# A change to a kernel

A Trainium2 kernel in Tile for eight cores. Each change is traced through the code before it is run; then its result is given, and at the end why.

## The inputs

From the reference program:

~~~python
kernel_name = 'mk_seq_postln_d1_jaxref_r4_fa5f1f'
~~~

The reference program's inputs, by name, type and shape, before any split over the cores:

~~~text
L0_attn_x: bfloat16 [8, 1024, 256]
L0_attn_Wq: bfloat16 [256, 256]
L0_attn_bq: bfloat16 [256]
L0_attn_Wdown: bfloat16 [256, 64]
L0_attn_bdown: bfloat16 [64]
L0_attn_Wup: bfloat16 [64, 512]
L0_attn_bup: bfloat16 [512]
L0_attn_Wout: bfloat16 [256, 256]
L0_attn_bout: bfloat16 [256]
L0_ffn_w_router: bfloat16 [256]
L0_ffn_W1: bfloat16 [256, 1024]
L0_ffn_b1: bfloat16 [1024]
L0_ffn_W2: bfloat16 [1024, 256]
L0_ffn_b2: bfloat16 [256]
~~~

## The kernel

This version passes the check below.

~~~python
import numpy as np
import concourse.bass as bass
import concourse.tile as tile
from concourse import mybir
from concourse.replica_groups import get_cc_xor_peer_info
F32 = mybir.dt.float32
BF16 = mybir.dt.bfloat16
ALU = mybir.AluOpType
ACTF = mybir.ActivationFunctionType
AX = mybir.AxisListType
ENG = mybir.EngineType
NB = 8
D = 256
H = 16
F = 1024
GROUPS = ((0, 1, 2), (3, 4, 5), (6, 7))
def input_shard_spec():
    return {"L0_attn_x": (None, ("core_a", "core_b", "hbm"), None)}
def kernel(tc, ins, outs):
    nc = tc.nc
    x = ins["L0_attn_x"]
    out = outs[0]
    from contextlib import ExitStack
    with ExitStack() as es:
        es.enter_context(tc.manual_schedule(engines={ENG.PE, ENG.Activation, ENG.DVE, ENG.Pool, ENG.SP}))
        const = es.enter_context(tc.tile_pool(name="const", bufs=1))
        work = es.enter_context(tc.tile_pool(name="work", bufs=2))
        keep = es.enter_context(tc.tile_pool(name="keep", bufs=1))
        small = es.enter_context(tc.tile_pool(name="small", bufs=4))
        ps = es.enter_context(tc.tile_pool(name="ps", bufs=1, space=bass.MemoryType.PSUM))
        x_sb = keep.tile([128, NB, D], BF16, name="x_sb")
        x1 = keep.tile([128, NB, D], BF16, name="x1")
        x1t = keep.tile([128, 2, NB * 128], BF16, name="x1t")
        score = keep.tile([128, NB], F32, name="score")
        sig = keep.tile([128, NB], F32, name="sig")
        wsel = keep.tile([128, NB], F32, name="wsel")
        srow = keep.tile([1, NB, 128], F32, name="srow")
        sgat = [keep.tile([1, 8, 128], F32, name=f"sgat{b}") for b in range(NB)]
        zout = keep.tile([128, NB, D], BF16, name="zout")
        land = [keep.tile([128, 8, D], BF16, name=f"land{b}") for b in range(NB)]
        wdown = const.tile([128, 2, 64], BF16, name="wdown")
        wup = const.tile([64, 512], BF16, name="wup")
        wq = const.tile([128, 2, D], BF16, name="wq")
        wout = const.tile([128, 2, D], BF16, name="wout")
        rows = const.tile([1, 6, 512], BF16, name="rows")
        bdown = const.tile([64, 1], BF16, name="bdown")
        wr_b = const.tile([128, D], BF16, name="wr_b")
        wr_c = const.tile([128, 2], BF16, name="wr_c")
        w1 = const.tile([128, 2, F], BF16, name="w1")
        w2 = const.tile([128, 8, D], BF16, name="w2")
        b1c = const.tile([128, 8], BF16, name="b1c")
        nc.sync.dma_start(out=wdown[:], in_=ins["L0_attn_Wdown"][:, :].rearrange("(k p) c -> p k c", p=128))
        nc.scalar.dma_start(out=wup[:], in_=ins["L0_attn_Wup"][:, :])
        nc.sync.dma_start(out=x_sb[:, 0:1, :], in_=x[0:1, :, :].rearrange("b t d -> t b d"))
        nc.scalar.dma_start(out=wq[:], in_=ins["L0_attn_Wq"][:, :].rearrange("(k p) c -> p k c", p=128))
        nc.sync.dma_start(out=bdown[:], in_=ins["L0_attn_bdown"][:].unsqueeze(1))
        nc.sync.dma_start(out=rows[0:1, 1, :], in_=ins["L0_attn_bup"][:].unsqueeze(0))
        nc.scalar.dma_start(out=rows[0:1, 0, 0:D], in_=ins["L0_attn_bq"][:].unsqueeze(0))
        nc.sync.dma_start(out=x_sb[:, 1:8, :], in_=x[1:8, :, :].rearrange("b t d -> t b d"))
        nc.sync.dma_start(out=wout[:], in_=ins["L0_attn_Wout"][:, :].rearrange("(k p) c -> p k c", p=128))
        nc.sync.dma_start(out=wr_b[:], in_=ins["L0_ffn_w_router"][:].unsqueeze(0).to_broadcast([128, D]))
        nc.sync.dma_start(out=rows[0:1, 2, 0:D], in_=ins["L0_attn_bout"][:].unsqueeze(0))
        nc.sync.dma_start(out=wr_c[:], in_=ins["L0_ffn_w_router"][:].rearrange("(k p) -> p k", p=128),
                          allow_slow_non_contiguous=True)
        nc.sync.dma_start(out=w1[:], in_=ins["L0_ffn_W1"][:, :].rearrange("(k p) c -> p k c", p=128))
        nc.sync.dma_start(out=b1c[:], in_=ins["L0_ffn_b1"][:].rearrange("(k p) -> p k", p=128),
                          allow_slow_non_contiguous=True)
        nc.sync.dma_start(out=w2[:], in_=ins["L0_ffn_W2"][:, :].rearrange("(k p) c -> p k c", p=128))
        nc.sync.dma_start(out=rows[0:1, 3, 0:D], in_=ins["L0_ffn_b2"][:].unsqueeze(0))
        ident = const.tile([128, 128], BF16, name="ident")
        nc.gpsimd.memset(ident[:], 0.0)
        nc.gpsimd.affine_select(out=ident[:], in_=ident[:], pattern=[[-1, 128]], compare_op=ALU.not_equal,
                                fill=1.0, base=0, channel_multiplier=1)
        e0 = const.tile([128, 128], BF16, name="e0")
        nc.gpsimd.memset(e0[:], 0.0)
        nc.gpsimd.memset(e0[0:1, :], 1.0)
        bias_all = const.tile([128, 4, 192], BF16, name="bias_all")
        nc.gpsimd.memset(bias_all[:], 0.0)
        identf = const.tile([128, 128], F32, name="identf")
        mhalf = const.tile([128, 1], F32, name="mhalf")
        nc.gpsimd.memset(mhalf[:], -0.5)
        jst = const.tile([128, 32], BF16, name="jst")
        tall = const.tile([128, 1920], BF16, name="tall")
        tie = const.tile([128, 1024], BF16, name="tie")
        sw = const.tile([128, 1], F32, name="sw")
        wall = const.tile([128, 2, 4, 192], BF16, name="wall")
        wdt = const.tile([64, 2, 128], BF16, name="wdt")
        wox = const.tile([128, 2, 258], BF16, name="wox")
        wlo = const.tile([128, 2, 2], BF16, name="wlo")
        acc = const.tile([128, 2, 2], F32, name="acc")
        junk = const.tile([128, D], F32, name="junk")
        xw = const.tile([128, 2, 258], BF16, name="xw")
        boutx = const.tile([128, 258], BF16, name="boutx")
        boutlo = const.tile([128, 2], BF16, name="boutlo")
        bacc = const.tile([1, 2], F32, name="bacc")
        b2x = const.tile([128, D], BF16, name="b2x")
        b1f = const.tile([128, 8], F32, name="b1f")
        with nc.allow_low_precision("0/1 sums"):
            nc.vector.tensor_reduce(out=jst[:], in_=ident[:].rearrange("p (i m) -> p m i", i=4), axis=AX.X, op=ALU.add)
        tbank = ps.tile([128, 4, 2, 128], BF16, name="tbank", tag="t")
        turn = [0]
        def tps():
            turn[0] += 1
            return tbank[:, turn[0] % 4]
        T = [dict() for _ in range(NB)]
        warm = const.tile([128, 512], BF16, name="warm")
        nc.vector.memset(warm[:], 0.0)
        warm_ps = ps.tile([128, 512], F32, name="warm_ps", tag="h", bufs=2)
        for _ in range(7):
            nc.tensor.matmul(warm_ps[:], warm[:, 0:128], warm[:], start=True, stop=True)
        def a1(b):
            t = T[b]
            xt_ps = tps()
            for k in range(2):
                nc.tensor.transpose(xt_ps[:, k, :], x_sb[:, b, 128 * k:128 * k + 128], ident[:])
            t["xt"] = xt = work.tile([128, 2, 128], BF16, name="xt", bufs=4)
            nc.scalar.copy(out=xt[:], in_=xt_ps)
        wdt_ps = tps()
        for k in range(2):
            nc.tensor.transpose(wdt_ps[0:64, k, :], wdown[:, k, :], ident[:])
        nc.vector.tensor_copy(out=wdt[:], in_=wdt_ps[0:64, :, :])
        a1(0)
        bps = ps.tile([128, 512], F32, name="bps", tag="y")
        for k in range(2):
            cps = ps.tile([128, 512], F32, name="cps", tag="h", bufs=2)
            nc.tensor.matmul(cps[:], wdt[:, k, :], wup[:], start=True, stop=True)
            src = cps[:].rearrange("p (g two d) -> p g two d", two=2, d=16)
            nc.vector.tensor_copy(
                out=wall[:, k, :, 64:128].rearrange("p q (g d) -> p q g d", d=4),
                in_=src[:, :, 0, :].rearrange("p g (q d) -> p q g d", d=4))
            nc.scalar.copy(
                out=wall[:, k, :, 128:192].rearrange("p q (g d) -> p q g d", d=16),
                in_=src[:, :, 1, :].rearrange("p (q g) d -> p q g d", g=4))
            nc.vector.tensor_copy(
                out=wall[:, k, :, 0:64].rearrange("p q (h d) -> p q h d", d=4),
                in_=wq[:, k, :].rearrange("p (h q d) -> p q h d", q=4, d=4))
        nc.tensor.matmul(bps[0:1, :], bdown[:], wup[:], start=True, stop=False)
        nc.tensor.matmul(bps[0:1, :], e0[0:1, 0:1], rows[0:1, 1, :], start=False, stop=True)
        bsrc = bps[0:1, :].rearrange("p (g two d) -> p g two d", two=2, d=16)
        nc.vector.tensor_copy(out=bias_all[0:1, :, 0:64].rearrange("p q (h d) -> p q h d", d=4),
                              in_=rows[0:1, 0, 0:D].rearrange("p (h q d) -> p q h d", q=4, d=4))
        nc.vector.tensor_copy(out=bias_all[0:1, :, 64:128].rearrange("p q (g d) -> p q g d", d=4),
                              in_=bsrc[:, :, 0, :].rearrange("p g (q d) -> p q g d", d=4))
        nc.scalar.copy(out=bias_all[0:1, :, 128:192].rearrange("p q (g d) -> p q g d", d=16),
                       in_=bsrc[:, :, 1, :].rearrange("p (q g) d -> p q g d", g=4))
        def late_constants():
            nc.gpsimd.tensor_copy(out=identf[:], in_=ident[:])
            nc.gpsimd.memset(xw[:], 0.0)
            for k in range(2):
                nc.gpsimd.tensor_copy(out=xw[:, k, 128 * k:128 * k + 128], in_=ident[:])
                nc.gpsimd.tensor_copy(out=xw[:, k, 256:257], in_=wr_c[:, k:k + 1])
                nc.gpsimd.memset(xw[:, k, 257:258], 1.0)
            nc.gpsimd.memset(boutx[:], 0.0)
            nc.gpsimd.memset(boutlo[:], 0.0)
            for k in range(2):
                nc.gpsimd.tensor_copy(out=wox[:, k, 0:256], in_=wout[:, k, :])
                nc.vector.scalar_tensor_tensor(out=junk[:], in0=wout[:, k, :], scalar=1.0, in1=wr_b[:],
                                               op0=ALU.mult, op1=ALU.mult, accum_out=acc[:, k, 0:1])
                nc.vector.tensor_reduce(out=acc[:, k, 1:2], in_=wout[:, k, :], axis=AX.X, op=ALU.add)
            nc.vector.tensor_copy(out=wox[:, :, 256:258], in_=acc[:])
            nc.vector.tensor_tensor(out=wlo[:], in0=acc[:], in1=wox[:, :, 256:258], op=ALU.subtract)
            nc.vector.tensor_reduce(out=sw[:], in_=wr_b[:], axis=AX.X, op=ALU.add)
            nc.gpsimd.tensor_copy(out=boutx[0:1, 0:256], in_=rows[0:1, 2, 0:D])
            nc.vector.scalar_tensor_tensor(out=junk[0:1, :], in0=rows[0:1, 2, 0:D], scalar=1.0, in1=wr_b[0:1, :],
                                           op0=ALU.mult, op1=ALU.mult, accum_out=bacc[:, 0:1])
            nc.vector.tensor_reduce(out=bacc[:, 1:2], in_=rows[0:1, 2, 0:D], axis=AX.X, op=ALU.add)
            nc.vector.tensor_copy(out=boutx[0:1, 256:258], in_=bacc[:])
            nc.vector.tensor_tensor(out=boutlo[0:1, :], in0=bacc[:], in1=boutx[0:1, 256:258], op=ALU.subtract)
            nc.gpsimd.memset(b2x[:], 0.0)
            nc.gpsimd.tensor_copy(out=b2x[0:1, :], in_=rows[0:1, 3, 0:D])
            nc.gpsimd.tensor_copy(out=b1f[:], in_=b1c[:])
        def tie_constant(step):
            if step == 0:
                nc.gpsimd.memset(tall[:], 0.0)
            elif step == 1:
                nc.gpsimd.affine_select(out=tall[:], in_=tall[:], pattern=[[1, 1920]], compare_op=ALU.is_ge,
                                        fill=-1e-30, base=-896, channel_multiplier=-1)
            else:
                pid = nc.gpsimd.partition_id()
                nc.gpsimd.tensor_copy(out=tie[:], in_=tall[:, bass.ds(896 - pid * 128, 1024)])
        cc = es.enter_context(tc.collective(
            replica_groups=[list(range(8))],
            shared_outs=[t[:] for t in sgat] + [t[:] for t in land], sems=16))
        GP = 14
        def a2(b):
            t = T[b]
            xt = t["xt"]
            qkv = ps.tile([128, 4, 256], F32, name="qkv", tag="qkv")
            for k in range(2):
                for i in range(4):
                    for q in range(4):
                        nc.tensor.matmul(qkv[32 * q:32 * q + 32, i, 0:192], xt[:, k, 32 * i:32 * i + 32],
                                         wall[:, k, q, :], start=(k == 0 and i % 2 == 0), stop=False, skip_group_check=True)
            for half in range(2):
                for q in range(4):
                    nc.tensor.matmul(qkv[32 * q:32 * q + 32, 2 * half:2 * half + 2, 0:192], e0[:, 0:32],
                                     bias_all[:, q, :].unsqueeze(1).to_broadcast([128, 2, 192]),
                                     start=False, stop=True, skip_group_check=True)
            t["qkvs"] = qkvs = work.tile([128, 3, 4, 64], BF16, name="qkvs", bufs=3)
            nc.scalar.copy(out=qkvs[:].rearrange("p s i c -> p i s c"),
                           in_=qkv[:, :, 0:192].rearrange("p i (s c) -> p i s c", s=3))
        def a3(b):
            t = T[b]
            qkvs = t["qkvs"]
            t["v2"] = v2 = work.tile([128, 256, 2], BF16, name="v2", bufs=4)
            nc.gpsimd.tensor_copy(out=v2[:], in_=qkvs[:, 2].rearrange("p i c -> p (i c)").unsqueeze(2)
                                  .to_broadcast([128, 256, 2]))
        def b1_(b):
            t = T[b]
            qkvs = t["qkvs"]
            t["pqk"] = pqk = work.tile([128, 4, 16, 16, 4], BF16, name="pqk")
            q_ = qkvs[:, 0].rearrange("p i (h d) -> p (i h) d", d=4)
            k_ = qkvs[:, 1].rearrange("p i (g d) -> p i g d", d=4)
            for eng, g0, g1 in ((nc.gpsimd, GP, 16), (nc.vector, 0, GP)):
                n = g1 - g0
                if n == 0:
                    continue
                eng.tensor_tensor(
                    out=pqk[:, :, :, g0:g1, :],
                    in0=q_.rearrange("p (i h) d -> p i h d", i=4).unsqueeze(3).to_broadcast([128, 4, 16, n, 4]),
                    in1=k_[:, :, g0:g1, :].unsqueeze(2).to_broadcast([128, 4, 16, n, 4]), op=ALU.mult)
        def b2_(b):
            t = T[b]
            pqk = t["pqk"]
            t["s"] = s_ps = ps.tile([128, 2, 256], F32, name="s_ps", tag="s")
            pq = pqk[:].rearrange("p i h g d -> p i (h g) d")
            for j in range(4):
                for i in range(4):
                    nc.tensor.matmul(s_ps[32 * i:32 * i + 32, 0, :], jst[:], pq[:, i, :, j],
                                     start=(j == 0), stop=(j == 3), skip_group_check=True)
            for j in range(4):
                for q in range(4):
                    nc.tensor.matmul(s_ps[32 * q:32 * q + 32, 1, :].rearrange("p (i g h) -> p i h g", g=4, i=4), jst[:],
                                     pqk[:, :, :, 4 * q:4 * q + 4, j],
                                     start=(j == 0), stop=False, skip_group_check=True)
        def c1(b):
            t = T[b]
            t["nmax"] = nmax = small.tile([128, 16], BF16, name="nmax")
            nc.vector.tensor_reduce(out=nmax[:], in_=t["s"][:, 0, :].rearrange("p (h g) -> p h g", g=16),
                                    axis=AX.X, op=ALU.max, negate=True)
        def c2(b):
            t = T[b]
            s_ps = t["s"]
            for i in range(4):
                for q in range(4):
                    nc.tensor.matmul(
                        s_ps[32 * q:32 * q + 32, 1, 64 * i:64 * i + 64].rearrange("p (g h) -> p g h", g=4),
                        ident[:, 32 * i:32 * i + 32], t["nmax"][:].unsqueeze(1).to_broadcast([128, 4, 16]),
                        start=False, stop=True, skip_group_check=True)
            t["e"] = e = work.tile([128, 4, 4, 16], BF16, name="e", bufs=3)
            nc.scalar.activation(out=e[:].rearrange("p i g h -> p (i g h)"), in_=s_ps[:, 1, :], func=ACTF.Exp, scale=0.25)
        def d1(b):
            t = T[b]
            t["pa"] = pa = work.tile([128, 16, 16, 16], BF16, name="pa")
            ev = t["e"][:].rearrange("p i g h -> p (i g) h")
            vv = t["v2"][:]
            for eng, a0, a1_ in ((nc.gpsimd, GP, 16), (nc.vector, 0, GP)):
                n = a1_ - a0
                if n == 0:
                    continue
                eng.tensor_tensor(
                    out=pa[:, a0:a1_].rearrange("p a d h -> p (a d) h").rearrange("p a (h u) -> p a h u", u=2),
                    in0=ev[:, a0:a1_].unsqueeze(2).to_broadcast([128, n, 16, 16]),
                    in1=vv[:, 16 * a0:16 * a1_, :].unsqueeze(2).to_broadcast([128, 16 * n, 8, 2]), op=ALU.mult)
        def d2(b):
            t = T[b]
            t["o"] = o_ps = ps.tile([128, 272], F32, name="o_ps", tag="o")
            for j in range(4):
                for i in range(4):
                    nc.tensor.matmul(o_ps[32 * i:32 * i + 32, 256:272], jst[:], t["e"][:, i, j, :],
                                     start=(j == 0), stop=(j == 3), skip_group_check=True)
            for j in range(4):
                for i in range(4):
                    nc.tensor.matmul(o_ps[32 * i:32 * i + 32, 0:256], jst[:],
                                     t["pa"][:, 4 * i + j].rearrange("p d h -> p (d h)"),
                                     start=(j == 0), stop=(j == 3), skip_group_check=True)
        def e1(b):
            t = T[b]
            o_ps = t["o"]
            rs = small.tile([128, 16], F32, name="rs")
            nc.vector.reciprocal(out=rs[:], in_=o_ps[:, 256:272])
            t["on"] = on = work.tile([128, 256], BF16, name="on")
            nc.vector.tensor_tensor(out=on[:].rearrange("p (h d) -> p d h", d=16),
                                    in0=o_ps[:, 0:256].rearrange("p (d h) -> p d h", h=16),
                                    in1=rs[:].unsqueeze(1).to_broadcast([128, 16, 16]), op=ALU.mult)
        def e2(b):
            t = T[b]
            ot_ps = tps()
            for k in range(2):
                nc.tensor.transpose(ot_ps[:, k, :], t["on"][:, 128 * k:128 * k + 128], ident[:])
            t["ot"] = ot = work.tile([128, 2, 128], BF16, name="ot")
            nc.scalar.copy(out=ot[:], in_=ot_ps)
        def e3(b):
            t = T[b]
            ot = t["ot"]
            t["y"] = y = ps.tile([128, 512], F32, name="y", tag="y")
            nc.tensor.matmul(y[:, 0:258], e0[:], boutx[:], start=True, stop=False, skip_group_check=True)
            nc.tensor.matmul(y[:, 256:258], e0[:], boutlo[:], start=False, stop=False, skip_group_check=True)
            for k in range(2):
                nc.tensor.matmul(y[:, 0:258], t["xt"][:, k, :], xw[:, k, :], start=False, stop=False,
                                 skip_group_check=True)
            for k in range(2):
                nc.tensor.matmul(y[:, 0:258], ot[:, k, :], wox[:, k, :], start=False, stop=False,
                                 skip_group_check=True)
                nc.tensor.matmul(y[:, 256:258], ot[:, k, :], wlo[:, k, :], start=False, stop=(k == 1),
                                 skip_group_check=True)
        def f1(b):
            t = T[b]
            y = t["y"]
            t["nm"] = nm = small.tile([128, 1], F32, name="nm")
            nc.vector.tensor_scalar(out=nm[:], in0=y[:, 257:258], scalar1=-1.0 / D, scalar2=None, op0=ALU.mult)
            t["t1"] = t1 = small.tile([128, 1], F32, name="t1")
            nc.vector.scalar_tensor_tensor(out=t1[:], in0=nm[:], scalar=sw[:], in1=y[:, 256:257],
                                           op0=ALU.mult, op1=ALU.add)
            sq = work.tile([128, D], BF16, name="sq")
            t["var"] = var = small.tile([128, 1], F32, name="var")
            nc.scalar.activation(out=sq[:], in_=y[:, 0:D], func=ACTF.Square, bias=nm[:], accum_out=var[:])
        def f2(b):
            t = T[b]
            y = t["y"]
            rstd = small.tile([128, 1], F32, name="rstd")
            nc.gpsimd.tensor_scalar(out=rstd[:], in0=t["var"][:], scalar1=1.0 / D, scalar2=1e-5, op0=ALU.mult, op1=ALU.add)
            nc.gpsimd.tensor_tensor(out=rstd[:], in0=rstd[:], in1=mhalf[:], op=ALU.pow)
            nmr = small.tile([128, 1], F32, name="nmr")
            nc.gpsimd.tensor_tensor(out=nmr[:], in0=t["nm"][:], in1=rstd[:], op=ALU.mult)
            nc.gpsimd.tensor_tensor(out=score[:, b:b + 1], in0=t["t1"][:], in1=rstd[:], op=ALU.mult)
            nc.scalar.activation(out=x1[:, b, :], in_=y[:, 0:D], func=ACTF.Identity, bias=nmr[:], scale=rstd[:])
        def f3(b):
            sr_ps = T[b]["y"][0:1, 384:512]
            nc.tensor.matmul(sr_ps, score[:, b:b + 1], identf[:], start=True, stop=True, skip_group_check=True)
            nc.scalar.copy(out=srow[:, b, :], in_=sr_ps)
            cc.remote_dma_broadcast_einops(sgat[b][:], srow[:, b, :], remote_sem=cc.sems[b], repeat="R p f -> S p R f")
        def g1(b):
            xt1_ps = tps()
            for k in range(2):
                nc.tensor.transpose(xt1_ps[:, k, :], x1[:, b, 128 * k:128 * k + 128], ident[:])
            nc.scalar.copy(out=x1t[:, :, 128 * b:128 * b + 128], in_=xt1_ps)
            th = small.tile([128, 1], F32, name="th")
            nc.scalar.activation(out=th[:], in_=score[:, b:b + 1], func=ACTF.Tanh, scale=0.5)
            nc.gpsimd.tensor_scalar(out=sig[:, b:b + 1], in0=th[:], scalar1=0.25, scalar2=0.25, op0=ALU.mult, op1=ALU.add)
        def r0(b):
            t = T[b]
            cc.wait_inc(cc.sems[b], 16, acquire=[sgat[b][:]])
            t["sall"] = sall = work.tile([128, 1024], F32, name="sall")
            nc.sync.dma_start(out=sall[:], in_=sgat[b][:].rearrange("p r f -> p (r f)").unsqueeze(1).to_broadcast([1, 128, 1024]))
        def r1(b):
            t = T[b]
            cmpj = work.tile([128, 1024], BF16, name="cmpj")
            rank = small.tile([128, 1], F32, name="rank")
            nc.vector.scalar_tensor_tensor(out=cmpj[:], in0=t["sall"][:], scalar=score[:, b:b + 1], in1=tie[:],
                                           op0=ALU.subtract, op1=ALU.is_gt, accum_out=rank[:])
            nc.vector.scalar_tensor_tensor(out=wsel[:, b:b + 1], in0=rank[:], scalar=511.5, in1=sig[:, b:b + 1],
                                           op0=ALU.is_lt, op1=ALU.mult)
        HT = {}
        def w1_(group, fbs):
            n = 128 * len(group)
            c0 = 128 * group[0]
            if group not in HT:
                HT[group] = work.tile([128, 8, 512], BF16, name="ht", bufs=3)
            ht = HT[group]
            for fb in fbs:
                h_ps = ps.tile([128, 512], F32, name="h_ps", tag="h", bufs=2)
                for k in range(2):
                    nc.tensor.matmul(h_ps[:, 0:n], w1[:, k, 128 * fb:128 * fb + 128], x1t[:, k, c0:c0 + n],
                                     start=(k == 0), stop=(k == 1))
                nc.scalar.activation(out=ht[:, fb, 0:n], in_=h_ps[:, 0:n], func=ACTF.Gelu_apprx_tanh,
                                     bias=b1f[:, fb:fb + 1])
        def w2_(group, gi):
            b = group[gi]
            ht = HT[group]
            p = ps.tile([128, 512], F32, name="p", tag="h", bufs=2)
            nc.tensor.matmul(p[:, 0:D], e0[:], b2x[:], start=True, stop=False)
            for fb in range(8):
                nc.tensor.matmul(p[:, 0:D], ht[:, fb, 128 * gi:128 * gi + 128], w2[:, fb, :],
                                 start=False, stop=(fb == 7))
            T[b]["p"] = p
        def z1(b):
            t = T[b]
            t["z"] = z = work.tile([128, D], F32, name="z")
            zs = small.tile([128, 1], F32, name="zs")
            nc.vector.scalar_tensor_tensor(out=z[:], in0=t["p"][:, 0:D], scalar=wsel[:, b:b + 1], in1=x1[:, b, :],
                                           op0=ALU.mult, op1=ALU.add, accum_out=zs[:])
            t["nm2"] = nm = small.tile([128, 1], F32, name="nm2")
            nc.vector.tensor_scalar(out=nm[:], in0=zs[:], scalar1=-1.0 / D, scalar2=None, op0=ALU.mult)
            sq2 = work.tile([128, D], BF16, name="sq2")
            t["var2"] = var2 = small.tile([128, 1], F32, name="var2")
            nc.scalar.activation(out=sq2[:], in_=z[:], func=ACTF.Square, bias=nm[:], accum_out=var2[:])
        def z2(b):
            t = T[b]
            rstd2 = small.tile([128, 1], F32, name="rstd2")
            nc.gpsimd.tensor_scalar(out=rstd2[:], in0=t["var2"][:], scalar1=1.0 / D, scalar2=0.25e-5, op0=ALU.mult, op1=ALU.add)
            nc.gpsimd.tensor_tensor(out=rstd2[:], in0=rstd2[:], in1=mhalf[:], op=ALU.pow)
            nc.vector.tensor_scalar(out=zout[:, b, :], in0=t["z"][:], scalar1=t["nm2"][:], scalar2=rstd2[:],
                                    op0=ALU.add, op1=ALU.mult)
        def send(tiles):
            for arm in tc.SwitchCoreId([ENG.Pool, ENG.SP], n=128):
                rank = arm.logical % 8
                if rank == 0:
                    for b in tiles:
                        nc.sync.dma_start(out=out[b, 0:128, :], in_=zout[:, b, :])
                else:
                    info = get_cc_xor_peer_info(arm.logical, rank)
                    for b in tiles:
                        cc.remote_dma(land[b][:, rank, :], zout[:, b, :], remote_sem=cc.sems[8 + b],
                                      pid=info.peer_pid, routing_id=info.peer_routing_id,
                                      dma_engine_mask=info.peer_dma_mask)
        def recv(tiles):
            for arm in tc.SwitchCoreId([ENG.Pool, ENG.SP], n=128):
                rank = arm.logical % 8
                if rank == 0:
                    total = 0
                    for r in range(1, 8):
                        total += bin(get_cc_xor_peer_info(arm.logical + r, r).peer_dma_mask).count("1")
                    for b in tiles:
                        cc.wait_inc(cc.sems[8 + b], total, acquire=[land[b][:]])
                        nc.sync.dma_start(out=out[b, 128:1024, :].rearrange("(r p) d -> p r d", p=128),
                                          in_=land[b][:, 1:8, :])
        def ok(b):
            return 0 <= b < NB
        G0, G1, G2 = GROUPS
        a2(0)
        for t in range(NB):
            if t == 6:
                w1_(G0, (0, 1))
            if t == 7:
                w2_(G0, 0)
            if ok(t - 2):
                e3(t - 2)
            if ok(t + 1):
                a1(t + 1)
            b1_(t)
            if t == 0:
                a3(0)
                late_constants()
            if t in (1, 2, 3):
                tie_constant(t - 1)
            if ok(t - 2):
                f1(t - 2)
            if ok(t + 1):
                a2(t + 1)
            if t == 6:
                w1_(G0, (2, 3))
            b2_(t)
            if t == 6:
                w1_(G0, (4, 5, 6, 7))
            if t == 7:
                z1(0)
                w2_(G0, 1)
            if ok(t - 1):
                d1(t - 1)
                d2(t - 1)
            if ok(t - 2):
                f2(t - 2)
            if ok(t + 1):
                a3(t + 1)
            c1(t)
            c2(t)
            if t == 7:
                z2(0)
                z1(1)
                w2_(G0, 2)
            if ok(t - 4):
                r1(t - 4)
            if ok(t - 2):
                f3(t - 2)
                g1(t - 2)
            if ok(t - 1):
                e1(t - 1)
                e2(t - 1)
            if ok(t - 3):
                r0(t - 3)
        e3(6)
        w1_(G1, (0, 1))
        f1(6)
        d1(7)
        z2(1)
        z1(2)
        w1_(G1, (2, 3, 4))
        d2(7)
        f2(6)
        z2(2)
        send((0, 1, 2))
        f3(6)
        g1(6)
        e1(7)
        e2(7)
        r1(4)
        r0(5)
        w1_(G1, (5, 6, 7))
        e3(7)
        f1(7)
        w2_(G1, 0)
        r1(5)
        f2(7)
        z1(3)
        f3(7)
        g1(7)
        w2_(G1, 1)
        z2(3)
        z1(4)
        r0(6)
        w1_(G2, (0, 1, 2, 3))
        w2_(G1, 2)
        z2(4)
        z1(5)
        w1_(G2, (4, 5, 6, 7))
        r1(6)
        z2(5)
        send((3, 4, 5))
        r0(7)
        w2_(G2, 0)
        r1(7)
        z1(6)
        w2_(G2, 1)
        z2(6)
        z1(7)
        send((6,))
        recv((0, 1, 2, 3, 4, 5))
        z2(7)
        send((7,))
        recv((6, 7))
~~~

## The check

Each version is built for the chip and then run in the instruction-level simulator with its race detector on. The run must end, and the outputs must be finite and agree with the reference within bounds. A version can fail by a data race, a semaphore race, a deadlock, NaN or inf, wrong values, a read of memory that it has not written, or a refusal by the build. The simulator fills memory that was never written with NaN and refuses most reads of bytes that still belong to an earlier tile. Tile gives a tile its slot at its first write; tiles of one tag take their slots in the order in which the code first writes them, while other ready work may be reordered; a deadlock over slots is found when the kernel is built.

## Change 1, to the kernel above

~~~diff
--- before.py
+++ after.py
@@ -13,7 +13,7 @@
 D = 256
 H = 16
 F = 1024
-GROUPS = ((0, 1, 2), (3, 4, 5), (6, 7))
+GROUPS = ((0, 1, 2, 3), (4, 5, 6, 7))
 def input_shard_spec():
     return {"L0_attn_x": (None, ("core_a", "core_b", "hbm"), None)}
 def kernel(tc, ins, outs):
@@ -35,7 +35,8 @@
         sig = keep.tile([128, NB], F32, name="sig")
         wsel = keep.tile([128, NB], F32, name="wsel")
         srow = keep.tile([1, NB, 128], F32, name="srow")
-        sgat = [keep.tile([1, 8, 128], F32, name=f"sgat{b}") for b in range(NB)]
+        sgall = keep.tile([NB, 8, 128], F32, name="sgall")
+        sgat = [sgall[b:b + 1] for b in range(NB)]
         zout = keep.tile([128, NB, D], BF16, name="zout")
         land = [keep.tile([128, 8, D], BF16, name=f"land{b}") for b in range(NB)]
         wdown = const.tile([128, 2, 64], BF16, name="wdown")
@@ -55,7 +56,11 @@
         nc.scalar.dma_start(out=wq[:], in_=ins["L0_attn_Wq"][:, :].rearrange("(k p) c -> p k c", p=128))
         nc.sync.dma_start(out=bdown[:], in_=ins["L0_attn_bdown"][:].unsqueeze(1))
         nc.sync.dma_start(out=rows[0:1, 1, :], in_=ins["L0_attn_bup"][:].unsqueeze(0))
-        nc.scalar.dma_start(out=rows[0:1, 0, 0:D], in_=ins["L0_attn_bq"][:].unsqueeze(0))
+        nc.sync.dma_start(out=rows[0:1, 0, 0:D], in_=ins["L0_attn_bq"][:].unsqueeze(0))
+        warm = const.tile([128, 512], BF16, name="warm")
+        nc.vector.memset(warm[:], 0.0)
+        wact = const.tile([128, 1], F32, name="wact")
+        nc.scalar.activation(out=wact[:], in_=warm[:, 0:1], func=ACTF.Exp)
         nc.sync.dma_start(out=x_sb[:, 1:8, :], in_=x[1:8, :, :].rearrange("b t d -> t b d"))
         nc.sync.dma_start(out=wout[:], in_=ins["L0_attn_Wout"][:, :].rearrange("(k p) c -> p k c", p=128))
         nc.sync.dma_start(out=wr_b[:], in_=ins["L0_ffn_w_router"][:].unsqueeze(0).to_broadcast([128, D]))
@@ -103,23 +108,27 @@
             turn[0] += 1
             return tbank[:, turn[0] % 4]
         T = [dict() for _ in range(NB)]
-        warm = const.tile([128, 512], BF16, name="warm")
-        nc.vector.memset(warm[:], 0.0)
         warm_ps = ps.tile([128, 512], F32, name="warm_ps", tag="h", bufs=2)
-        for _ in range(7):
+        for _ in range(5):
             nc.tensor.matmul(warm_ps[:], warm[:, 0:128], warm[:], start=True, stop=True)
         def a1(b):
             t = T[b]
             xt_ps = tps()
             for k in range(2):
                 nc.tensor.transpose(xt_ps[:, k, :], x_sb[:, b, 128 * k:128 * k + 128], ident[:])
-            t["xt"] = xt = work.tile([128, 2, 128], BF16, name="xt", bufs=4)
+            t["xt"] = xt = work.tile([128, 2, 128], BF16, name="xt", bufs=6)
             nc.scalar.copy(out=xt[:], in_=xt_ps)
         wdt_ps = tps()
         for k in range(2):
             nc.tensor.transpose(wdt_ps[0:64, k, :], wdown[:, k, :], ident[:])
         nc.vector.tensor_copy(out=wdt[:], in_=wdt_ps[0:64, :, :])
         a1(0)
+        for k in range(2):
+            nc.vector.tensor_copy(
+                out=wall[:, k, :, 0:64].rearrange("p q (h d) -> p q h d", d=4),
+                in_=wq[:, k, :].rearrange("p (h q d) -> p q h d", q=4, d=4))
+        nc.vector.tensor_copy(out=bias_all[0:1, :, 0:64].rearrange("p q (h d) -> p q h d", d=4),
+                              in_=rows[0:1, 0, 0:D].rearrange("p (h q d) -> p q h d", q=4, d=4))
         bps = ps.tile([128, 512], F32, name="bps", tag="y")
         for k in range(2):
             cps = ps.tile([128, 512], F32, name="cps", tag="h", bufs=2)
@@ -131,44 +140,43 @@
             nc.scalar.copy(
                 out=wall[:, k, :, 128:192].rearrange("p q (g d) -> p q g d", d=16),
                 in_=src[:, :, 1, :].rearrange("p (q g) d -> p q g d", g=4))
-            nc.vector.tensor_copy(
-                out=wall[:, k, :, 0:64].rearrange("p q (h d) -> p q h d", d=4),
-                in_=wq[:, k, :].rearrange("p (h q d) -> p q h d", q=4, d=4))
         nc.tensor.matmul(bps[0:1, :], bdown[:], wup[:], start=True, stop=False)
         nc.tensor.matmul(bps[0:1, :], e0[0:1, 0:1], rows[0:1, 1, :], start=False, stop=True)
         bsrc = bps[0:1, :].rearrange("p (g two d) -> p g two d", two=2, d=16)
-        nc.vector.tensor_copy(out=bias_all[0:1, :, 0:64].rearrange("p q (h d) -> p q h d", d=4),
-                              in_=rows[0:1, 0, 0:D].rearrange("p (h q d) -> p q h d", q=4, d=4))
         nc.vector.tensor_copy(out=bias_all[0:1, :, 64:128].rearrange("p q (g d) -> p q g d", d=4),
                               in_=bsrc[:, :, 0, :].rearrange("p g (q d) -> p q g d", d=4))
         nc.scalar.copy(out=bias_all[0:1, :, 128:192].rearrange("p q (g d) -> p q g d", d=16),
                        in_=bsrc[:, :, 1, :].rearrange("p (q g) d -> p q g d", g=4))
-        def late_constants():
-            nc.gpsimd.tensor_copy(out=identf[:], in_=ident[:])
-            nc.gpsimd.memset(xw[:], 0.0)
+        def late_pool(step):
+            if step == 0:
+                nc.gpsimd.memset(xw[:], 0.0)
+                for k in range(2):
+                    nc.gpsimd.tensor_copy(out=xw[:, k, 128 * k:128 * k + 128], in_=ident[:])
+                    nc.gpsimd.tensor_copy(out=xw[:, k, 256:257], in_=wr_c[:, k:k + 1])
+                    nc.gpsimd.memset(xw[:, k, 257:258], 1.0)
+            else:
+                nc.gpsimd.memset(boutx[:], 0.0)
+                nc.gpsimd.memset(boutlo[:], 0.0)
+                for k in range(2):
+                    nc.gpsimd.tensor_copy(out=wox[:, k, 0:256], in_=wout[:, k, :])
+                nc.gpsimd.tensor_copy(out=boutx[0:1, 0:256], in_=rows[0:1, 2, 0:D])
+                nc.gpsimd.tensor_copy(out=identf[:], in_=ident[:])
+                nc.gpsimd.memset(b2x[:], 0.0)
+                nc.gpsimd.tensor_copy(out=b2x[0:1, :], in_=rows[0:1, 3, 0:D])
+                nc.gpsimd.tensor_copy(out=b1f[:], in_=b1c[:])
+        def late_dve():
             for k in range(2):
-                nc.gpsimd.tensor_copy(out=xw[:, k, 128 * k:128 * k + 128], in_=ident[:])
-                nc.gpsimd.tensor_copy(out=xw[:, k, 256:257], in_=wr_c[:, k:k + 1])
-                nc.gpsimd.memset(xw[:, k, 257:258], 1.0)
-            nc.gpsimd.memset(boutx[:], 0.0)
-            nc.gpsimd.memset(boutlo[:], 0.0)
-            for k in range(2):
-                nc.gpsimd.tensor_copy(out=wox[:, k, 0:256], in_=wout[:, k, :])
                 nc.vector.scalar_tensor_tensor(out=junk[:], in0=wout[:, k, :], scalar=1.0, in1=wr_b[:],
                                                op0=ALU.mult, op1=ALU.mult, accum_out=acc[:, k, 0:1])
                 nc.vector.tensor_reduce(out=acc[:, k, 1:2], in_=wout[:, k, :], axis=AX.X, op=ALU.add)
-            nc.vector.tensor_copy(out=wox[:, :, 256:258], in_=acc[:])
-            nc.vector.tensor_tensor(out=wlo[:], in0=acc[:], in1=wox[:, :, 256:258], op=ALU.subtract)
-            nc.vector.tensor_reduce(out=sw[:], in_=wr_b[:], axis=AX.X, op=ALU.add)
-            nc.gpsimd.tensor_copy(out=boutx[0:1, 0:256], in_=rows[0:1, 2, 0:D])
             nc.vector.scalar_tensor_tensor(out=junk[0:1, :], in0=rows[0:1, 2, 0:D], scalar=1.0, in1=wr_b[0:1, :],
                                            op0=ALU.mult, op1=ALU.mult, accum_out=bacc[:, 0:1])
+            nc.vector.tensor_copy(out=wox[:, :, 256:258], in_=acc[:])
             nc.vector.tensor_reduce(out=bacc[:, 1:2], in_=rows[0:1, 2, 0:D], axis=AX.X, op=ALU.add)
+            nc.vector.tensor_tensor(out=wlo[:], in0=acc[:], in1=wox[:, :, 256:258], op=ALU.subtract)
             nc.vector.tensor_copy(out=boutx[0:1, 256:258], in_=bacc[:])
+            nc.vector.tensor_reduce(out=sw[:], in_=wr_b[:], axis=AX.X, op=ALU.add)
             nc.vector.tensor_tensor(out=boutlo[0:1, :], in0=bacc[:], in1=boutx[0:1, 256:258], op=ALU.subtract)
-            nc.gpsimd.memset(b2x[:], 0.0)
-            nc.gpsimd.tensor_copy(out=b2x[0:1, :], in_=rows[0:1, 3, 0:D])
-            nc.gpsimd.tensor_copy(out=b1f[:], in_=b1c[:])
         def tie_constant(step):
             if step == 0:
                 nc.gpsimd.memset(tall[:], 0.0)
@@ -180,45 +188,55 @@
                 nc.gpsimd.tensor_copy(out=tie[:], in_=tall[:, bass.ds(896 - pid * 128, 1024)])
         cc = es.enter_context(tc.collective(
             replica_groups=[list(range(8))],
-            shared_outs=[t[:] for t in sgat] + [t[:] for t in land], sems=16))
+            shared_outs=[sgall[:]] + [t[:] for t in land], sems=16))
         GP = 14
-        def a2(b):
+        def a2(b, split=False):
             t = T[b]
             xt = t["xt"]
             qkv = ps.tile([128, 4, 256], F32, name="qkv", tag="qkv")
-            for k in range(2):
-                for i in range(4):
-                    for q in range(4):
-                        nc.tensor.matmul(qkv[32 * q:32 * q + 32, i, 0:192], xt[:, k, 32 * i:32 * i + 32],
-                                         wall[:, k, q, :], start=(k == 0 and i % 2 == 0), stop=False, skip_group_check=True)
+            t["qkvs"] = qkvs = work.tile([128, 3, 4, 64], BF16, name="qkvs", bufs=3)
+            def evict(i0, i1, s0, s1):
+                nc.scalar.copy(out=qkvs[:, s0:s1, i0:i1, :].rearrange("p s i c -> p i s c"),
+                               in_=qkv[:, i0:i1, 64 * s0:64 * s1].rearrange("p i (s c) -> p i s c", s=s1 - s0))
             for half in range(2):
+                for k in range(2):
+                    for i in (2 * half, 2 * half + 1):
+                        for q in range(4):
+                            nc.tensor.matmul(qkv[32 * q:32 * q + 32, i, 0:192], xt[:, k, 32 * i:32 * i + 32],
+                                             wall[:, k, q, :], start=(k == 0 and i % 2 == 0), stop=False,
+                                             skip_group_check=True)
                 for q in range(4):
                     nc.tensor.matmul(qkv[32 * q:32 * q + 32, 2 * half:2 * half + 2, 0:192], e0[:, 0:32],
                                      bias_all[:, q, :].unsqueeze(1).to_broadcast([128, 2, 192]),
                                      start=False, stop=True, skip_group_check=True)
-            t["qkvs"] = qkvs = work.tile([128, 3, 4, 64], BF16, name="qkvs", bufs=3)
-            nc.scalar.copy(out=qkvs[:].rearrange("p s i c -> p i s c"),
-                           in_=qkv[:, :, 0:192].rearrange("p i (s c) -> p i s c", s=3))
+                if split:
+                    evict(2 * half, 2 * half + 2, 0, 2)
+            if split:
+                evict(0, 4, 2, 3)
+            else:
+                evict(0, 4, 0, 3)
         def a3(b):
             t = T[b]
             qkvs = t["qkvs"]
             t["v2"] = v2 = work.tile([128, 256, 2], BF16, name="v2", bufs=4)
             nc.gpsimd.tensor_copy(out=v2[:], in_=qkvs[:, 2].rearrange("p i c -> p (i c)").unsqueeze(2)
                                   .to_broadcast([128, 256, 2]))
-        def b1_(b):
+        def b1_(b, split=False):
             t = T[b]
             qkvs = t["qkvs"]
             t["pqk"] = pqk = work.tile([128, 4, 16, 16, 4], BF16, name="pqk")
-            q_ = qkvs[:, 0].rearrange("p i (h d) -> p (i h) d", d=4)
+            q_ = qkvs[:, 0].rearrange("p i (h d) -> p i h d", d=4)
             k_ = qkvs[:, 1].rearrange("p i (g d) -> p i g d", d=4)
-            for eng, g0, g1 in ((nc.gpsimd, GP, 16), (nc.vector, 0, GP)):
-                n = g1 - g0
-                if n == 0:
-                    continue
+            if split:
+                parts = ((nc.vector, 0, 2, 0, 16), (nc.vector, 2, 4, 0, 16))
+            else:
+                parts = ((nc.gpsimd, 0, 4, GP, 16), (nc.vector, 0, 4, 0, GP))
+            for eng, i0, i1, g0, g1 in parts:
+                n, m = g1 - g0, i1 - i0
                 eng.tensor_tensor(
-                    out=pqk[:, :, :, g0:g1, :],
-                    in0=q_.rearrange("p (i h) d -> p i h d", i=4).unsqueeze(3).to_broadcast([128, 4, 16, n, 4]),
-                    in1=k_[:, :, g0:g1, :].unsqueeze(2).to_broadcast([128, 4, 16, n, 4]), op=ALU.mult)
+                    out=pqk[:, i0:i1, :, g0:g1, :],
+                    in0=q_[:, i0:i1].unsqueeze(3).to_broadcast([128, m, 16, n, 4]),
+                    in1=k_[:, i0:i1, g0:g1, :].unsqueeze(2).to_broadcast([128, m, 16, n, 4]), op=ALU.mult)
         def b2_(b):
             t = T[b]
             pqk = t["pqk"]
@@ -235,7 +253,7 @@
                                      start=(j == 0), stop=False, skip_group_check=True)
         def c1(b):
             t = T[b]
-            t["nmax"] = nmax = small.tile([128, 16], BF16, name="nmax")
+            t["nmax"] = nmax = small.tile([128, 16], BF16, name="nmax", bufs=3)
             nc.vector.tensor_reduce(out=nmax[:], in_=t["s"][:, 0, :].rearrange("p (h g) -> p h g", g=16),
                                     axis=AX.X, op=ALU.max, negate=True)
         def c2(b):
@@ -329,7 +347,7 @@
             sr_ps = T[b]["y"][0:1, 384:512]
             nc.tensor.matmul(sr_ps, score[:, b:b + 1], identf[:], start=True, stop=True, skip_group_check=True)
             nc.scalar.copy(out=srow[:, b, :], in_=sr_ps)
-            cc.remote_dma_broadcast_einops(sgat[b][:], srow[:, b, :], remote_sem=cc.sems[b], repeat="R p f -> S p R f")
+            cc.remote_dma_broadcast_einops(sgat[b], srow[:, b, :], remote_sem=cc.sems[b], repeat="R p f -> S p R f")
         def g1(b):
             xt1_ps = tps()
             for k in range(2):
@@ -340,9 +358,9 @@
             nc.gpsimd.tensor_scalar(out=sig[:, b:b + 1], in0=th[:], scalar1=0.25, scalar2=0.25, op0=ALU.mult, op1=ALU.add)
         def r0(b):
             t = T[b]
-            cc.wait_inc(cc.sems[b], 16, acquire=[sgat[b][:]])
-            t["sall"] = sall = work.tile([128, 1024], F32, name="sall")
-            nc.sync.dma_start(out=sall[:], in_=sgat[b][:].rearrange("p r f -> p (r f)").unsqueeze(1).to_broadcast([1, 128, 1024]))
+            cc.wait_inc(cc.sems[b], 16, acquire=[sgat[b]])
+            t["sall"] = sall = work.tile([128, 1024], F32, name="sall", bufs=6)
+            nc.sync.dma_start(out=sall[:], in_=sgat[b].rearrange("p r f -> p (r f)").unsqueeze(1).to_broadcast([1, 128, 1024]))
         def r1(b):
             t = T[b]
             cmpj = work.tile([128, 1024], BF16, name="cmpj")
@@ -356,7 +374,7 @@
             n = 128 * len(group)
             c0 = 128 * group[0]
             if group not in HT:
-                HT[group] = work.tile([128, 8, 512], BF16, name="ht", bufs=3)
+                HT[group] = work.tile([128, 8, 512], BF16, name="ht", bufs=2)
             ht = HT[group]
             for fb in fbs:
                 h_ps = ps.tile([128, 512], F32, name="h_ps", tag="h", bufs=2)
@@ -417,105 +435,120 @@
                                           in_=land[b][:, 1:8, :])
         def ok(b):
             return 0 <= b < NB
-        G0, G1, G2 = GROUPS
-        a2(0)
+        G0, G1 = GROUPS
+        a2(0, split=True)
+        a1(1)
         for t in range(NB):
-            if t == 6:
-                w1_(G0, (0, 1))
-            if t == 7:
-                w2_(G0, 0)
+            if ok(t - 2):
+                d2(t - 2)
+            if ok(t - 1):
+                c2(t - 1)
+            b1_(t, split=(t == 0))
+            if t == 0:
+                a3(0)
+                late_pool(0)
+            if ok(t - 2):
+                e1(t - 2)
+            if ok(t - 3):
+                f2(t - 3)
+            if ok(t + 1):
+                a2(t + 1)
+            b2_(t)
+            if ok(t - 2):
+                e2(t - 2)
+            if ok(t + 2):
+                a1(t + 2)
+            if ok(t - 1):
+                d1(t - 1)
+            if ok(t + 1):
+                a3(t + 1)
+            if t == 0:
+                late_pool(1)
+            if t in (1, 2, 3):
+                tie_constant(t - 1)
+            if ok(t - 3):
+                f3(t - 3)
+                g1(t - 3)
+            if t == 1:
+                late_dve()
             if ok(t - 2):
                 e3(t - 2)
-            if ok(t + 1):
-                a1(t + 1)
-            b1_(t)
-            if t == 0:
-                a3(0)
-                late_constants()
-            if t in (1, 2, 3):
-                tie_constant(t - 1)
+            c1(t)
             if ok(t - 2):
                 f1(t - 2)
-            if ok(t + 1):
-                a2(t + 1)
-            if t == 6:
-                w1_(G0, (2, 3))
-            b2_(t)
-            if t == 6:
-                w1_(G0, (4, 5, 6, 7))
-            if t == 7:
-                z1(0)
-                w2_(G0, 1)
-            if ok(t - 1):
-                d1(t - 1)
-                d2(t - 1)
-            if ok(t - 2):
-                f2(t - 2)
-            if ok(t + 1):
-                a3(t + 1)
-            c1(t)
-            c2(t)
-            if t == 7:
-                z2(0)
-                z1(1)
-                w2_(G0, 2)
-            if ok(t - 4):
-                r1(t - 4)
-            if ok(t - 2):
-                f3(t - 2)
-                g1(t - 2)
-            if ok(t - 1):
-                e1(t - 1)
-                e2(t - 1)
-            if ok(t - 3):
-                r0(t - 3)
+            if ok(t - 5):
+                r0(t - 5)
+        d2(6)
+        c2(7)
+        e1(6)
+        f2(5)
+        w1_(G0, (0,))
+        d1(7)
+        e2(6)
+        w1_(G0, (1,))
+        f3(5)
+        g1(5)
         e3(6)
-        w1_(G1, (0, 1))
         f1(6)
-        d1(7)
-        z2(1)
-        z1(2)
-        w1_(G1, (2, 3, 4))
+        w1_(G0, (2, 3))
         d2(7)
+        r0(3)
         f2(6)
-        z2(2)
-        send((0, 1, 2))
+        e1(7)
+        e2(7)
+        w1_(G0, (4,))
         f3(6)
         g1(6)
-        e1(7)
-        e2(7)
-        r1(4)
-        r0(5)
-        w1_(G1, (5, 6, 7))
         e3(7)
         f1(7)
-        w2_(G1, 0)
-        r1(5)
+        w1_(G0, (5, 6, 7))
         f2(7)
-        z1(3)
+        r1(0)
+        r0(4)
         f3(7)
         g1(7)
+        w2_(G0, 0)
+        z1(0)
+        r1(1)
+        r1(2)
+        r0(5)
+        z2(0)
+        w2_(G0, 1)
+        z1(1)
+        r1(3)
+        z2(1)
+        w1_(G1, (0, 1))
+        w2_(G0, 2)
+        z1(2)
+        z2(2)
+        w1_(G1, (2, 3))
+        w2_(G0, 3)
+        z1(3)
+        r0(6)
+        z2(3)
+        send((0, 1))
+        w1_(G1, (4, 5))
+        r1(4)
+        r0(7)
+        send((2, 3))
+        w1_(G1, (6, 7))
+        r1(5)
+        recv((0, 1, 2, 3))
+        w2_(G1, 0)
+        r1(6)
+        z1(4)
         w2_(G1, 1)
-        z2(3)
-        z1(4)
-        r0(6)
-        w1_(G2, (0, 1, 2, 3))
-        w2_(G1, 2)
+        r1(7)
         z2(4)
         z1(5)
-        w1_(G2, (4, 5, 6, 7))
-        r1(6)
+        w2_(G1, 2)
         z2(5)
-        send((3, 4, 5))
-        r0(7)
-        w2_(G2, 0)
-        r1(7)
         z1(6)
-        w2_(G2, 1)
+        send((4, 5))
+        w2_(G1, 3)
         z2(6)
         z1(7)
         send((6,))
-        recv((0, 1, 2, 3, 4, 5))
         z2(7)
         send((7,))
-        recv((6, 7))
+        recv((4, 5, 6, 7))
~~~

### Trace

Step 1. Inventory, in diff order.
- `GROUPS` becomes two groups of four; this touches `ht` columns 0:512 and `x1t`.
- Eight one-row `sgat` tiles become partitions of `sgall` [8,8,128].
- The `bq` load moves to the sync queue; `warm` moves earlier; `wact` is new.
- Warm matmuls go from 7 to 5; `xt` bufs go from 4 to 6.
- The `wq` and `bq` copies move ahead of the `cps` work.
- `late_constants` splits into `late_pool(0)`, `late_pool(1)` and `late_dve`.
- `shared_outs` takes `sgall[:]`.
- `a2` goes half by half, with optional split eviction; `b1_` gets an optional i split.
- `nmax` bufs become 3, `sall` 6, `ht` 2.
- The whole schedule is rewritten, with sends and receives regrouped.

Step 2. `GROUPS`. With n = 512, `h_ps[:, 0:n]` is 512 fp32 = 2048 bytes, exactly one bank and the legal matmul width. `ht` has 512 columns, and gi = 3 reads 384:512. For G1, c0 = 512 and `x1t` ends at 1024. Both fit.

Step 3. `sgall`. Does any slice collide or leave its tile? `sgat[b]` is `sgall[b:b + 1]`, shape [1,8,128], the old shape, on partition b. `srow[:, b, :]` stays on partition 0; a DMA may move between partitions. Writers for different b touch different partitions. `r0(b)` waits `cc.wait_inc(cc.sems[b], 16, acquire=[sgat[b]])` and then reads only partition b, so a late broadcast for b+1 cannot touch those bytes. Each b keeps its own semaphore, so one broadcast cannot fill another's count. The old `sgat[b][:]` was an access pattern, and the slice is one too. How the collective registers a part of a shared output is not printed for `acquire`, though `land[b][:, rank, :]` already sends into part of one. No engine instruction uses `sgall`, so an odd start partition reaches no engine operand.

Step 4. Startup. `warm` is set by DVE before `wact` reads column 0; the dependency is tracked. `wact` is [128,1] F32 in SBUF, a legal ACT output, and nobody reads it. `wall[..., 0:64]` needs only `wq`, loaded above; `bias_all` row 0 columns 0:64 comes after the Pool memset of `bias_all`, and `rows[0:1, 0, 0:D]` is loaded on the sync queue. The columns written later are disjoint: 64:128 and 128:192.

Step 5. Constants. Is each written before its first read in code order?
- `xw`: `late_pool(0)` at t=0; read by `e3(0)` at t=2.
- `wox` 0:256, `boutx`, `boutlo` memsets, `identf`, `b2x`, `b1f`: `late_pool(1)` at t=0.
- `wox` 256:258, `wlo`, `boutx` 256:258, `boutlo` row 0, `sw`: `late_dve` at t=1, after the memsets that would wipe them.
- Inside `late_dve`, `acc` is complete for both k before `wox` is copied, `bacc` has both columns before its copy, and `boutlo` follows that copy.
- `f1(0)` at t=2 reads `sw`; `f3(0)` at t=3 reads `identf`; `tie` is done at t=3, long before `r1(0)`.

Nothing is read ahead of its writer.

Step 6. `a2` accumulation. `qkv` holds 256 fp32 per i, so i=0,1 are bank 0 and i=2,3 bank 1. For half 0: k=0, i=0 has start for each q and clears that bank × quadrant; i=1 has no start, finds clear bits and overwrites; k=1 adds; bias adds over both. Half 1 repeats this in bank 1, where i=2 starts. Could half 1's start erase half 0? The zero region is one bank, as the Trainium skill's PSUM page states, so no. With split, ACT reads bank 0 while PE writes bank 1. `evict(0, 4, 2, 3)` reads columns 128:192 after both halves. The evictions cover s 0:2 for i 0:2 and 2:4, then s=2 for all i, so `qkvs` is complete. Both sides have shape [128, m, s, 64].

Step 7. `b1_` split. Parts are i 0:2 and 2:4 with g 0:16, covering `pqk` fully. in0 has i step 64 and h step 4 × 16, which join; that leaves (ih), g step 0, d. in1 has i, h step 0, (g d). Three free dims each, as in the unsplit form. Without split, g 14:16 on Pool and 0:14 on DVE also cover all. All inputs are SBUF starting at partition 0, so the DVE quadrant hang cannot arise.

Step 8. PSUM tags over the loop, since the engines run in written order and a later tile before an earlier tile's last read can be a cycle.
- `s`: at t=1, `c2(0)` ends s(0), then `b2_(1)` writes s(1). At t=7, `c2(6)` comes before `b2_(7)`, and `c2(7)` follows the loop.
- `y`: at t=2 `e3(0)` comes long after `bps`. At t=3: `f2(0)`, `f3(0)`, then `e3(1)`. At t=7: `f2(4)`, `f3(4)`, then `e3(5)`. Tail: `f3(5)`, `e3(6)`, `f1(6)`, `f2(6)`, `f3(6)`, `e3(7)`.
- `o`: `d2(t-2)` then `e1(t-2)` each trip; tail `d2(6)`, `e1(6)`, `d2(7)`, `e1(7)`.
- `h`: each `p` is read by its `z1` before two newer tiles of the tag are needed: `w2_(G0, 0)`, `z1(0)`, `w2_(G0, 1)`, `z1(1)`, and so to `z1(7)`.
- `t`: one bank, four regions, accesses tracked in order; these bf16 transposes never accumulate.

The bank total is 1+2+1+2+1+1 = 8, unchanged.

Step 9. SBUF tags. `xt`: at trip t `a1(t+2)` is written while xt(t-2) awaits `e3(t-2)`, five live of six. `e`, bufs 3: e(t-2) ends at `d2(t-2)` before `c2(t-1)`. `pa`: `d2(t-2)` comes before `d1(t-1)`. `v2`: a3(t+1) against d1(t-1), at most three live. `nmax`: one live. `sall`: r0(0..3) precede `r1(0)`, then r0(4); four live of six. `ht`: exactly two groups for two slots. `z`: `z1(5)` comes after `z2(4)`; one or two live. Space: `sgat` gives back 28672 bytes, `ht` 8192, `xt` costs 1024, `sall` 16384; the net shrinks.

Step 10. Data order in the tail. G0 needs x1t of b 0..3; `g1(3)` ran at t=6, before `w1_(G0, (0,))`. G1 needs `g1(7)`, placed before `w1_(G1, (0, 1))`. Each `z1(b)` follows `r1(b)`: 0; 1; 2; 3; r1(4), r1(5), r1(6) before `z1(4)`; r1(7) before `z1(5)`. Each `r1` follows its `r0` and `g1`.

Step 11. Cross-core waits. `r0(0)` at t=5 waits for `f3(0)` of all cores, issued at t=3; `r0(2)` at t=7 for t=5; `r0(3)` for t=6; `r0(7)` follows `f3(7)`. Could rank 0 stall others in `recv((0, 1, 2, 3))`? Before it, rank 0 has issued every score broadcast, and the other ranks reach `send((2, 3))` needing nothing later from rank 0. Final `recv((4, 5, 6, 7))` follows all sends. Every zout slice sent has its `z2` first, and sems 8+b are each waited once with the unchanged total.

Step 12. Weighing. No fault was followed to the end. The riskiest new access is the partition slice of `sgall` as a remote destination and acquire; it is held by `cc.wait_inc(cc.sems[b], 16, acquire=[sgat[b]])` with one semaphore and one partition per b. What remains is how the builder treats a partial acquire. The forecast is a pass.

Verdict before the run: it passes the check (chance of passing: 83 in 100).

### Result

The version passed the check.

## Why change 1 passed

A near version deadlocked:

~~~text
concourse.bass_interp.DeadlockException: Deadlock detected!
Tile xt_811 (needed by I-812, InstTensorCopy from kernel.py::120) is waiting for a slot of tag 'xt' (without tag= or offset=, a tile's tag is its name) of pool 'work' (bufs=4); all of that tag's slots are held by xt_269, xt_361, xt_475, xt_636.
If the tiles on a line above must be live at the same time, raise bufs= for their tag or give some of them another tag.
Core 0, ins I-822, InstTensorCopy from kernel.py::349 deadlocked waiting for instruction I-812, InstTensorCopy from kernel.py::120 to start in instruction I-822
[cut]
~~~

From that version to this one:

~~~diff
--- before.py
+++ after.py
@@ -117,5 +117,5 @@
             for k in range(2):
                 nc.tensor.transpose(xt_ps[:, k, :], x_sb[:, b, 128 * k:128 * k + 128], ident[:])
-            t["xt"] = xt = work.tile([128, 2, 128], BF16, name="xt", bufs=4)
+            t["xt"] = xt = work.tile([128, 2, 128], BF16, name="xt", bufs=6)
             nc.scalar.copy(out=xt[:], in_=xt_ps)
         wdt_ps = tps()
@@ -254,5 +254,5 @@
         def c1(b):
             t = T[b]
-            t["nmax"] = nmax = small.tile([128, 16], BF16, name="nmax")
+            t["nmax"] = nmax = small.tile([128, 16], BF16, name="nmax", bufs=3)
             nc.vector.tensor_reduce(out=nmax[:], in_=t["s"][:, 0, :].rearrange("p (h g) -> p h g", g=16),
                                     axis=AX.X, op=ALU.max, negate=True)
~~~

The weakest place is the `xt` ring. In trip t `a1(t + 2)` claims a slot while xt(t-2) still awaits `e3(t - 2)`, so five tiles are live; `bufs=6` holds them.

With `bufs=4` the build deadlocked: xt_811 waited on four held slots. The two lines that the message names are the `xt` copy of `a1` and the `srow` copy of `f3`. `f3` first runs in trip 3, and the two instructions are only ten ids apart, so this is trip 3. There `a1(5)` wants a slot and xt(1) to xt(4) hold all four. The oldest, xt(1), is freed by `e3(1)`. `e3(1)` needs the single slot of tag `y`, which `f3(0)` still reads with `nc.scalar.copy(out=srow[:, b, :], in_=sr_ps)`. That copy stands behind the `a1(5)` copy on the Activation engine, which matches I-822 waiting for I-812 to start. In trip 2 `a1(4)` could still get xt(0)'s slot, because `e3(0)` waits for no later Activation copy.

The rule comes from the message and the code: live tiles of a tag need that many slots when their release sits behind the claim. The older kernel ran `a1(t + 1)` after `e3(t - 2)`, so four were enough.

The `nmax` edit only lowers the pool's 4 to 3; each tile is read by `c2(t - 1)` before `c1(t)`.

On a chip. No chip run of this version is shown, and a pass in the simulator leaves that open.

The trace in hindsight. The forecast was right. Step 9 decided it: "five live of six" recounts correctly as xt(t-2) to xt(t+2), and step 8 supplies the `y` order that completes the near version's cycle. Step 9 gives the count without following what four slots would do, and step 12 ranks the `sgall` slice as riskiest instead. The doubt about a partial `acquire` is settled for the checker by the pass. Step 11's answer about rank 0 also stands: `cc.wait_inc`, as used here, only declares a count and holds no engine. What waits in `recv((0, 1, 2, 3))` is rank 0's DMA that reads `land[b]`, and it comes after every score broadcast that the other ranks need.

To carry over. When a software pipeline under a manual schedule moves a tile's first write earlier, count the tiles still awaiting their last reader in a steady trip against `bufs`, and follow that reader through its own single-slot tags back to the engine queue of the new write.
